# Multi-head attention with latent projections, then a routed low-rank feed-forward layer

A Trainium2 kernel in raw Bass, and a series of changes to it. Each change is traced through the code, then its result is given.

The kernel runs eight groups of four heads, and each head passes through four windows made of two kinds of attention and two halves of the sequence. SP issues the loads, the PE does every matmul and transpose into PSUM, ACT makes exponentials and high parts, the DVE makes row maxima, low parts and output sums, and Pool does rotary additions and low parts of weights. Operands are split into a high and a low part, and `mm3` forms a product from three matmuls. The pieces listed by `pieces_of`, which are projections, value transposes and output tiles, are fitted between attention blocks and share `bankX` and `scores[1][:, 1, :]`. Only counting semaphores order the engines: `x_ready` marks a piece in PSUM, `x_free` and `rope_raw` mark a bank read out, and `rope_half`, `rope_cos`, `rope_sum`, `rope_hi` and `rope_lo` follow each rotation.

## The inputs

The reference program's inputs, by name, type and shape:

~~~text
L0_attn_hidden_states: float32 [1, 1024, 512]
L0_attn_w_q: float32 [512, 4096]
L0_attn_w_k: float32 [512, 1024]
L0_attn_w_v: float32 [512, 1024]
L0_attn_w_o: float32 [4096, 512]
L0_attn_w_lq: float32 [512, 128]
L0_attn_w_lk: float32 [128, 4096]
L0_attn_w_lv: float32 [512, 4096]
L0_attn_w_lo: float32 [4096, 512]
L0_ffn_W: float32 [512, 512]
L0_ffn_b: float32 [512]
L0_ffn_A: float32 [8, 16, 512]
L0_ffn_B: float32 [8, 512, 16]
L0_ffn_router_W: float32 [8, 512]
L0_ffn_router_b: float32 [8]
~~~

## The kernel

This version passes the check below. Parts that the changes do not touch are left out, as marked.

~~~python
from contextlib import ExitStack
import numpy as np
import concourse.bass as bass
from concourse import mybir
F32 = mybir.dt.float32
F32R = mybir.dt.float32r
ALU = mybir.AluOpType
ACT = mybir.ActivationFunctionType
AX = mybir.AxisListType
P = 128
S, D = 1024, 512
H, KVH, HD = 32, 8, 128
E, R, O = 8, 16, 512
GROUP = H // KVH
NT, ND = S // P, D // P
CH = 512
TPC = CH // P
HALF = HD // 2
THETA = 10000.0
SCALE = 1.0 / float(np.sqrt(HD))
EPS = 1e-5
LORA_SCALING = 32 / 16
Q_START, Q_STOP = 34 + 72 + 1, S - 1
MASKED = -3.0e38
RING = 3
WINDOWS = [(0, 0), (0, 1), (1, 0), (1, 1)]
NW = len(WINDOWS)
BLOCKS = [TPC * (c + 1) for _, c in WINDOWS]
BLOCK0 = [sum(BLOCKS[:w]) for w in range(NW)]
BPH = sum(BLOCKS)
TILE_SLOTS = [[0, 1, 1, 2], [1, 2, 4, 6], [0, 0, 1, 1], [3, 4, 5, 6]]
def pieces_of(w, hh, more):
    next_group = more and hh == GROUP - 1
    if w == 0:
        return {0: ("LK", 0), 1: ("LK", 1), 3: ("LV", 0)}
    if w == 1:
        return {0: ("LV", 1), 1: ("OUT1", 0), 2: ("OUT1", 1), 3: ("LVT", 0), 5: ("LVT", 1), 6: ("OUT1", 2),
                7: ("OUT1", 3)}
    if w == 2:
        ahead = {0: ("K", 0), 1: ("K", 1), 2: ("V", 0)} if next_group else {}
        return {**ahead, 3: ("Q", 0)} if more else {}
    ahead = {0: ("Q", 1)} if more else {}
    if next_group:
        ahead.update({1: ("V", 1), 2: ("VT", 0), 3: ("VT", 1)})
    slots = (4, 5, 6, 7) if hh == GROUP - 1 else (2, 4, 5, 7)
    return {**ahead, **{s: ("OUT0", n) for n, s in enumerate(slots)}}
ROPE = ("Q", "K", "LK")
# ... lines 48 to 58 left out
X_AT, XPG, FREE_AT, FREES_PER_GROUP = number_pieces()
X_BEFORE = 10
FREES_BEFORE = 6
ROPES_BEFORE = 4
ROPES_PER_GROUP = 2 * (2 * GROUP + 1)
VTS_PER_GROUP = 2 * (GROUP + 1)
LOADS_BEFORE = 6
LOADS_PER_GROUP = 5 * GROUP + 2
C_T, C_PV, C_OS, C_OL = 1, 3, 2, 1
# ... lines 68 to 71 left out
def attn_ffn_kernel(nc, x_in, w_q, w_k, w_v, w_o, w_lq, w_lk, w_lv, w_out_latent, W, b, A, B, router_W, router_b,
                    cos_in, sin_in, mask_in, ident_in, pick_in,
                    averaged_in, out, inverses):
    with ExitStack() as ctx:
        def sb(name, shape, dt=F32):
            return ctx.enter_context(nc.sbuf_tensor(name, shape, dt))
        def pair(name, shape):
            return sb(name + "_hi", shape, F32R), sb(name + "_lo", shape, F32R)
        def sem(name):
            return ctx.enter_context(nc.semaphore(name))
# ... lines 82 to 88 left out
        QT = pair("QT", [P, 2, S])
        KT = pair("KT", [P, S])
        LKT = pair("LKT", [P, S])
        V = pair("V", [P, NT, HD])
        LV = pair("LV", [P, NT, HD])
        vT = sb("vT", [P, S])
        probs = [sb(f"probs{c}", [P, p_offset(c, TPC)]) for c in range(2)]
        PT = pair("PT", [P, 2, CH])
        PTD = pair("PTD", [P, 2 * P])
        OT = pair("OT", [P, 2, S])
# ... lines 99 to 115 left out
        std = inv_b[:, 0, 192:192 + 4 * NT].rearrange("p (n i) -> p n i", i=NT)
        scores = [ctx.enter_context(nc.psum_tensor(f"scores{i}", [P, 2, CH], F32)) for i in range(2)]
        bankT = [ctx.enter_context(nc.psum_tensor(f"bankT{i}", [P, CH], F32)) for i in range(2)]
        bankO = ctx.enter_context(nc.psum_tensor("bankO", [P, CH], F32))
        bankX = ctx.enter_context(nc.psum_tensor("bankX", [P, CH], F32))
        banksX = [bankX[:, :], scores[1][:, 1, :]]
        x_loaded, w_loaded = [sem("x_loaded0"), sem("x_loaded1")], [sem("w_loaded0"), sem("w_loaded1")]
        consts_loaded = sem("consts_loaded")
        ident_loaded, ffn_loaded, router_loaded = sem("ident_loaded"), sem("ffn_loaded"), sem("router_loaded")
        out_stored = sem("out_stored")
        scored, transposed, pv_done, x_ready = sem("scored"), sem("transposed"), sem("pv_done"), sem("x_ready")
        row_maxed, pt_lo, x_free, o_scaled, inverted = (sem("row_maxed"), sem("pt_lo"), sem("x_free"),
                                                        sem("o_scaled"), sem("inverted"))
        dve_step, act_step = sem("dve_step"), sem("act_step")
        exped, pt_hi, w_hi, rope_hi, o_hi, v_hi = (sem("exped"), sem("pt_hi"), sem("w_hi"), sem("rope_hi"),
                                                   sem("o_hi"), sem("v_hi"))
        inverses_stored, inverses_loaded = sem("inverses_stored"), sem("inverses_loaded")
        rope_raw, rope_half, rope_cos = sem("rope_raw"), sem("rope_half"), sem("rope_cos")
        rope_sum, rope_lo, o_lo, w_lo, cleared = (sem("rope_sum"), sem("rope_lo"), [sem("o_lo0"), sem("o_lo1")], sem("w_lo"),
                                                  sem("cleared"))
        xn_made, xt_ready, xt_hi, xt_lo = sem("xn_made"), sem("xt_ready"), sem("xt_hi"), sem("xt_lo")
        f_ready, f_hi, f_lo, f_free = sem("f_ready"), sem("f_hi"), sem("f_lo"), sem("f_free")
        f_chain, mask_made, score_seen = sem("f_chain"), sem("mask_made"), sem("score_seen")
        xt_used, y_ready, y_added, y_biased = sem("xt_used"), sem("y_ready"), sem("y_added"), sem("y_biased")
        f32 = lambda ap: ap.bitcast(F32)
        def block_no(g, hh, w, j):
            return (g * GROUP + hh) * BPH + BLOCK0[w] + j
# ... lines 143 to 148 left out
        def n_piece(g, hh, w, s):
            skipped = 8 if isinstance(g, int) and g == KVH - 1 and (hh, w) == (GROUP - 1, NW - 1) else 0
            return g * XPG + (X_BEFORE + X_AT[hh, w, s] + 1 - skipped)
        def n_free(g, hh, w, s):
            skipped = 4 if isinstance(g, int) and g == KVH - 1 and (hh, w) == (GROUP - 1, NW - 1) else 0
            return g * FREES_PER_GROUP + (FREES_BEFORE + FREE_AT[hh, w, s] + 1 - skipped)
        def piece_bank(hh, w, s, more):
            return (sorted(pieces_of(w, hh, more)).index(s) + (w == 1)) % 2 if w in (1, 3) else 0
        def bank_x_taken(eng, g, hh, w, s, last):
            bank = piece_bank(hh, w, s, not (last and hh == GROUP - 1))
            ahead = [(h2, w2, s2, name) for h2, w2, more in windows(g, last) for s2, name in
                     sorted(pieces_of(w2, h2, more).items())
                     if (h2, w2, s2) < (hh, w, s) and piece_bank(h2, w2, s2, more) == bank]
            if bank and not (ahead and ahead[-1][:2] == (hh, w)):
                eng.wait_ge(row_maxed, tiles_made(g, hh, w))
                return
            if not ahead:
                eng.wait_ge(x_free, g * FREES_PER_GROUP + FREES_BEFORE)
                return
            h2, w2, s2, (name, n) = ahead[-1]
            if name in ROPE:
                eng.wait_ge(rope_raw, rope_no(g, h2, name, n) + 1)
            else:
                eng.wait_ge(x_free, n_free(g, h2, w2, s2))
        def rope_no(g, hh, name, n):
            base = g * ROPES_PER_GROUP + (ROPES_BEFORE + 4 * hh)
            return base + {"LK": 0, "K": 2, "Q": 4 if hh == GROUP - 1 else 2}[name] + n
        def vt_no(g, hh, name, n):
            return g * VTS_PER_GROUP + (2 + 2 * hh + {"LVT": 0, "VT": 2}[name] + n)
# ... lines 178 to 187 left out
        def windows(g, last):
            for hh in range(GROUP):
                for w in range(NW):
                    yield hh, w, not (last and hh == GROUP - 1)
        def ring_slot(hh, w, j):
            ahead = sum(BLOCKS[k] - 1 for k in range(w)) + j
            return None if j == BLOCKS[w] - 1 else ahead % 2
        def pt_place(half, hh, w, j):
            slot = ring_slot(hh, w, j)
            if slot is None:
# ... lines 198 to 211 left out
        WT = [h[:, :, :].rearrange("p a b -> p (a b)").rearrange("p (k n) -> p k n", k=ND) for h in QT]
        AT = [h[:, 0:CH].rearrange("p (k n) -> p k n", k=ND) for h in LKT]
        BT = [h[:, 0:O] for h in KT]
# ... lines 215 to 223 left out
        N_JOBS = ND + 3
        block = ctx.enter_context(nc.Block())
        @block.sync
        def _(sp):
            def load_x(half):
                tiles = slice(half * TPC, (half + 1) * TPC)
                sp.dma_start(acc[:, tiles, :], x_in[0, half * CH:(half + 1) * CH, :].rearrange("(i p) d -> p i d", p=P))\
                    .then_inc(x_loaded[half], 16)
            def load(no, slot, src):
                if not (isinstance(no, int) and no < 2):
                    sp.wait_ge(w_lo, no - 1)
                width = CH if len(src.shape) == 3 or src.shape[1] == CH else HD
                place = stage[:, slot, 0:width]
# ... lines 237 to 239 left out
            def columns(w, at):
                return w[:, bass.ds(at, HD)].rearrange("(k p) n -> p k n", p=P)
# ... lines 242 to 246 left out
            for place, src in ((cos, cos_in), (sin, sin_in), (vT, mask_in)):
                sp.dma_start(place[:, :], src).then_inc(consts_loaded, 16)
            for no, src in enumerate((columns(w_lq, 0), columns(w_v, 0), w_lk[:, 0:HD], columns(w_lv, 0))):
                load(no + 2, no % 2, src)
            def spread_inverses(g, hh, w):
                unit, c = unit_no(g, hh, w), WINDOWS[w][1]
                sp.wait_ge(inverted, unit + 1)
                sp.dma_start(inverses[w % 2].rearrange("(p t) -> p t", p=P), rinv[:, c, :]).then_inc(inverses_stored, 16)
                sp.wait_ge(inverses_stored, 16 * (unit + 1))
                sp.wait_ge(o_scaled, unit - 1 + C_OS)
                sp.dma_start(inv_b[:, w % 2, :], inverses[w % 2].rearrange("(a n) -> a n", a=1).broadcast_to([P, CH]))\
                    .then_inc(inverses_loaded, 16)
            def group_of_heads(g, last):
                for hh in range(GROUP):
                    more = not (last and hh == GROUP - 1)
                    here = (g * GROUP + hh) * HD
                    after = (g * GROUP + hh + 1) * HD
                    def fetch(name, src):
                        no = load_no(g, hh, name)
                        load(no, load_no(0, hh, name) % 2, src)
# ... lines 267 to 274 left out
                    if not more:
                        for k, src in enumerate((w_o[bass.ds(here, HD), :], w_out_latent[bass.ds(here, HD), :])):
                            load(load_no(g, hh, "Wk") + k, (load_no(0, hh, "Wk") + k) % 2, src)
                        spread_inverses(g, hh, 1)
                        sp.wait_ge(rope_lo, rope_no(g, hh, "LK", 1) + 1)
                        for k, table in enumerate((cos, sin)):
                            sp.dma_start(table[:, :].rearrange("p (k n) -> p k n", k=2),
                                         W[2 * k * P:2 * (k + 1) * P, :].rearrange("(k p) n -> p k n", p=P))\
                                .then_inc(ffn_loaded, 16)
                        sp.dma_start(rw_raw, router_W).then_inc(ffn_loaded, 16)
                        sp.wait_ge(x_ready, n_piece(g, hh, 1, 5))
                        sp.dma_start(A_raw, A.rearrange("e r d -> (e r) d")).then_inc(ffn_loaded, 16)
                        for k in range(ND):
                            sp.dma_start(B_raw[:, k, :].rearrange("p (e r) -> p e r", e=E),
                                         B[:, k * P:(k + 1) * P, :].rearrange("e p r -> p e r")).then_inc(ffn_loaded, 16)
                        spread_inverses(g, hh, 2)
                        sp.wait_ge(transposed, n_transposed(g, hh, 2, BLOCKS[2] - 1))
                        sp.dma_start(bias, b.rearrange("(a n) -> a n", a=1).broadcast_to([P, D]))\
                            .then_inc(router_loaded, 16)
                        sp.dma_start(r_bias, router_b.rearrange("(a n) -> a n", a=1).broadcast_to([P, E]))\
                            .then_inc(router_loaded, 16)
                        sp.dma_start(pick, pick_in).then_inc(router_loaded, 16)
                        sp.dma_start(averaged, averaged_in).then_inc(router_loaded, 16)
                        spread_inverses(g, hh, 3)
                        continue
                    spread_inverses(g, hh, 1)
                    if hh == GROUP - 1:
                        fetch("Wo", w_o[bass.ds(here, HD), :])
                    fetch("Wlo", w_out_latent[bass.ds(here, HD), :])
                    spread_inverses(g, hh, 2)
                    fetch("Wlk", w_lk[:, bass.ds(after, HD)])
                    fetch("Wlv", columns(w_lv, after))
                    spread_inverses(g, hh, 3)
            for g in range(KVH):
                group_of_heads(g, g == KVH - 1)
            for i in range(NT):
                sp.wait_ge(y_added, NT + i + 1)
                sp.dma_start(out[0, i * P:(i + 1) * P, :], acc[:, i, :]).then_inc(out_stored, 16)
            sp.wait_ge(out_stored, 16 * NT)
        @block.tensor
        def _(pe):
            def mm3(place, left, right, start, stop):
                pe.matmul(place, left[1], right[0], start=start, stop=False)
                pe.matmul(place, left[0], right[1], start=False, stop=False)
                return pe.matmul(place, left[0], right[0], start=False, stop=stop)
            def both(pair_, *index):
                return [h[index] for h in pair_]
            ALL = slice(None)
            def normalised_transpose(made, i):
# ... lines 324 to 329 left out
                mm.then_inc(xt_ready, 1)
            def project(weights, n, bank=0, place=None):
                for k in range(ND):
                    mm = mm3(banksX[bank] if place is None else place, both(weights, ALL, k, ALL), both(xnT, ALL, k, slice(n * CH, n * CH + CH)),
                             k == 0, k == ND - 1)
                return mm
            def value_transposes(n, bank=0):
                for i in range(TPC):
                    mm = pe.transpose(banksX[bank][:, i * P:(i + 1) * P],
                                      vT[:, (n * TPC + i) * P:(n * TPC + i + 1) * P], ident[:, :])
                return mm
# ... lines 341 to 359 left out
            def transpose_block(g, hh, w, j):
                c = WINDOWS[w][1]
                no = block_no(g, hh, w, j)
                if not (isinstance(no, int) and no < 2):
                    pe.wait_ge(pt_lo, no - 1)
                for t in range(max(0, j - TPC * c), TPC):
                    if j == 0:
                        pe.wait_ge(exped, tiles_made(g, hh, w) - TPC + t + 1)
                    at = p_offset(c, t) + j * P
                    mm = pe.transpose(bankT[j % 2][:, t * P:(t + 1) * P],
                                      probs[c][:, at:at + P], ident[:, :])
                mm.then_inc(transposed, 1)
# ... lines 372 to 384 left out
            def piece(g, hh, w, s, name, n):
                bank_x_taken(pe, g, hh, w, s, g_last[0])
                bank = piece_bank(hh, w, s, not (g_last[0] and hh == GROUP - 1))
                if name == "LK":
                    pe.wait_ge(w_lo, n_latent_load(g, hh, "Wlk"))
                    mm = mm3(bankX[:, :], both(Wlk, ALL, ALL), both(lqT, ALL, slice(n * CH, n * CH + CH)), True, True)
                elif name == "LV":
                    pe.wait_ge(w_lo, n_latent_load(g, hh, "Wlv"))
                    mm = project(Wlv, n, bank)
                elif name in ("LVT", "VT"):
                    mm = value_transposes(n, bank)
                elif name == "Q":
                    pe.wait_ge(w_lo, load_no(g, hh, "Wq") + 1)
                    mm = project(Wq, n, bank)
                elif name == "K":
                    pe.wait_ge(w_lo, load_no(g, hh, "Wk") + 1)
                    mm = project(Wk, n, bank)
                elif name == "V":
                    pe.wait_ge(w_lo, load_no(g, hh, "Wv") + 1)
                    mm = project(Wv, n, bank)
                elif name == "OUT0":
                    pe.wait_ge(w_lo, out_weights(g, hh, g_last[0]))
                    pe.wait_ge(o_lo[0], n_out_low(g, hh, 1))
                    mm = out_tile(0, n, bank)
                else:
                    pe.wait_ge(o_lo[1], n_out_low(g, hh, 0) - 1)
                    mm = out_tile(1, n, bank)
                mm.then_inc(x_ready, 1)
# ... lines 413 to 428 left out
            def out_weights(g, hh, last):
                if last and hh == GROUP - 1:
                    return load_no(g, hh, "Wk") + 2
                return load_no(g, hh, "Wlo") + 1
            def group_of_heads(g, last):
                g_last[0] = last
                for hh, w, more in windows(g, last):
                    nw, nhh = (w + 1) % NW, hh + (w == NW - 1)
                    def next_transposes(j):
                        if nhh < GROUP:
                            transpose_block(g, nhh, nw, j)
                        elif more:
                            transpose_block(g + 1, 0, 0, j)
                    for s in range(BLOCKS[w]):
                        if more or w < NW - 1:
                            for t in range(TPC):
                                if TILE_SLOTS[w][t] != s:
                                    continue
                                no = tiles_made(g, hh, w) + t
                                if t == 0 and w in (1, 2):
                                    pe.wait_ge(rope_lo, rope_no(g, hh, "LK", w - 1) + 1)
                                if t == 0 and w == 3:
                                    pe.wait_ge(rope_lo, rope_no(g, hh, "Q", 0) + 1)
                                if t == 0 and w == 0:
                                    pe.wait_ge(rope_lo, rope_no(g, hh, "LK", 0))
                                if t == 1 and w == 0:
                                    pe.wait_ge(x_free, g * FREES_PER_GROUP + FREES_BEFORE if hh == 0 else
                                               n_free(g, hh - 1, 3, 7))
                                if t == 1 and w == 2:
                                    pe.wait_ge(x_free, n_free(g, hh, 1, 7))
                                score_tile(no, t % 2, nhh, WINDOWS[nw][0], WINDOWS[nw][1], t)
                        if s in pieces_of(w, hh, more):
                            piece(g, hh, w, s, *pieces_of(w, hh, more)[s])
                        if w == NW - 1 and not more and s < N_JOBS:
                            ffn_transpose(s)
                        if s + 2 < BLOCKS[w]:
                            transpose_block(g, hh, w, s + 2)
                        if s == 0 and w in (0, 2):
                            if w == 2:
                                pe.wait_ge(x_free, n_free(g, hh, 1, 5))
                            elif hh == 0:
                                pe.wait_ge(x_free, g * FREES_PER_GROUP + FREES_BEFORE)
                        if s == BLOCKS[w] - 1:
                            next_transposes(0)
                        pv_block(g, hh, w, s)
                    next_transposes(1)
# ... lines 475 to 480 left out
            for n in range(2):
                for x, weights in enumerate(places):
                    if n == 0:
                        pe.wait_ge(w_lo, x + 1)
                        pe.wait_ge(xt_lo, TPC)
                    elif x == 0:
                        pe.wait_ge(xt_lo, NT)
                    if n:
                        pe.wait_ge(*((rope_raw, x + 1) if x < 2 else (x_free, x - 1)))
                    project(weights, n, place=four[x]).then_inc(x_ready, 1)
                    if n == 0 and x < 2:
                        normalised_transpose(0, TPC + 2 * x)
                        normalised_transpose(0, TPC + 2 * x + 1)
            pe.wait_ge(rope_raw, 4)
            pe.wait_ge(rope_lo, 2)
            for t in range(TPC):
                if t == 1:
                    pe.wait_ge(x_free, 3)
                score_tile(t, t % 2, 0, 0, 0, t)
            for n in range(2):
                pe.wait_ge(x_free, 4)
                value_transposes(n, n).then_inc(x_ready, 1)
            transpose_block(0, 0, 0, 0)
            transpose_block(0, 0, 0, 1)
            for g in range(KVH):
                group_of_heads(g, g == KVH - 1)
            for n in range(TPC):
                pe.wait_ge(x_free, n_free(KVH - 1, GROUP - 1, 3, 7) + n - 1)
                if n == 0:
                    pe.wait_ge(o_lo[1], 2 * H + C_OL)
                out_tile(1, n, n % 2).then_inc(x_ready, 1)
            def tail_tile(i):
                if i == 0:
                    pe.wait_ge(pt_lo, H * BPH)
                    pe.wait_ge(router_loaded, 16 * 4)
                    pe.wait_ge(x_free, n_free(KVH - 1, GROUP - 1, 3, 7) + TPC)
                normalised_transpose(NT, i)
                for k in range(ND):
# ... lines 519 to 553 left out
            for i in range(NT):
                if i % TPC == 0:
                    pe.wait_ge(f_lo, N_JOBS + 2 + i // TPC)
                rows = slice(i * P, (i + 1) * P)
                mm3(y_bank(NT + i), both(tT, ALL, rows), BT, True, True).then_inc(y_ready, 1)
        @block.scalar
        def _(act):
            def copy(place, src):
                return act.activation(place, src, ACT.Copy)
            def root(step, half):
                t = slice(half * TPC, (half + 1) * TPC)
                act.wait_ge(dve_step, 2 * step + 1)
                act.activation(std[:, 1, t], std[:, 0, t], ACT.Sqrt).then_inc(act_step, 1)
            def normalised_hi(made, tiles):
                for i in tiles:
                    act.wait_ge(xt_ready, made + i + 1)
                    copy(xnT[0][:, :, i * P:(i + 1) * P], bankT[i % 2][:, :].rearrange("p (k n) -> p k n", k=ND))\
                        .then_inc(xt_hi, 1)
# ... lines 572 to 601 left out
            def value_high(n_x, place, n, bank=0):
                act.wait_ge(x_ready, n_x)
                copy(place[:, n * TPC:(n + 1) * TPC, :], banksX[bank].rearrange("p (k n) -> p k n", k=TPC))\
                    .then_inc(v_hi, 1)
# ... lines 606 to 609 left out
            def block_hi(g, hh, w, j):
                no = block_no(g, hh, w, j)
                c = WINDOWS[w][1]
                if not (isinstance(no, int) and no == 0):
                    ahead = 2 if (j < 2 or j == BLOCKS[w] - 1) else 1
                    act.wait_ge(pv_done, no - ahead + C_PV)
                else:
                    act.wait_ge(cleared, 1)
                act.wait_ge(transposed, n_transposed(g, hh, w, j))
                copy(pt_place(0, hh, w, j), bankT[j % 2][:, block_columns(c, j):CH]).then_inc(pt_hi, 1)
            highs = [{(0, 3): ("LK", 0), (1, 0): ("LK", 1), (3, 1): ("Q", 0), (3, 3): ("Q", 1)} for _ in range(GROUP)]
            highs[GROUP - 1].update({(2, 3): ("K", 0), (3, 0): ("K", 1)})
            def group_of_heads(g, last):
                for hh, w, more in windows(g, last):
# ... lines 624 to 626 left out
                    for s in range(BLOCKS[w]):
# ... lines 628 to 653 left out
                        if (w, s) in highs[hh]:
                            name, n = highs[hh][w, s]
                            if (w, s) in ((0, 3), (2, 3), (3, 1)):
                                act.wait_ge(scored, tiles_made(g, hh, w))
                            if more or name == "LK":
                                place = {"LK": LKT[0][:, n * CH:(n + 1) * CH],
# ... lines 660 to 664 left out
                        if w == 1 and s == (4 if hh == GROUP - 1 else 1) and more:
                            act.wait_ge(x_ready, n_piece(g, hh, 0, 0))
                            fetched(g, hh, "Wq", Wq)
                        if w == 2 and s < 2:
                            if s == 0:
                                act.wait_ge(x_ready, n_piece(g, hh, 1, 7))
                            name, places = (("Wo", Wo), ("Wlo", Wlo))[s]
                            fetched(g, hh, name, places, load_no(0, hh, "Wk") + s if third else None)
# ... lines 673 to 675 left out
                    for j in range(2):
                        if nhh < GROUP:
                            block_hi(g, nhh, nw, j)
                        elif more:
                            block_hi(g + 1, 0, 0, j)
                    act.wait_ge(x_ready, n_piece(g, hh, *((0, 0) if c == 0 else (1, 7))))
                    act.wait_ge(o_scaled, unit_no(g, hh, w) + 1 + C_OS)
                    copy(OT[0][:, kind, c * CH:(c + 1) * CH], o_raw[:, w % 2, :]).then_inc(o_hi, 1)
            weights_hi(0, 0, 1, Wq)
# ... lines 685 to 694 left out
            def first_latent(n):
                act.wait_ge(x_ready, 3 + 4 * n)
                copy(lqT[0][:, n * CH:(n + 1) * CH], four[2]).then_inc(v_hi, 1)
            normalised_hi(0, range(TPC, TPC + 2))
            weights_hi(3, 1, 2, Wv)
# ... lines 700 to 712 left out
            first_high(3)
            weights_hi(5, 1, 3, Wlv)
            for n in range(2):
                value_high(9 + n, V[0], n, n)
            block_hi(0, 0, 0, 0)
            block_hi(0, 0, 0, 1)
            for g in range(KVH):
                group_of_heads(g, g == KVH - 1)
            for half in range(2):
                root(2 + half, half)
                normalised_hi(NT, range(half * TPC, (half + 1) * TPC))
            act.wait_ge(f_free, 1)
            act.activation(soft[:, 2, :], soft[:, 0, :], ACT.Exp, bias=soft[:, 1, 0:1], scale=1.0,
                           accum_out=soft[:, 1, 1:2]).then_inc(act_step, 1)
            for n in range(2):
                act.wait_ge(f_free, 2 + n)
                copy(tT[0][:, n * CH:(n + 1) * CH], o_raw[:, n, :]).then_inc(f_hi, 1)
        @block.vector
        def _(dve):
            def statistics(step, half):
                tiles = range(half * TPC, (half + 1) * TPC)
                for i in tiles:
# ... lines 735 to 741 left out
                t = slice(tiles[0], tiles[-1] + 1)
                dve.tensor_scalar(std[:, 0, t], mv[:, t, 1], EPS, None, ALU.add).then_inc(dve_step, 1)
            def inverse_std(step, half):
                t = slice(half * TPC, (half + 1) * TPC)
                dve.wait_ge(act_step, step + 1)
# ... lines 747 to 758 left out
            def normalise(made, i):
# ... lines 760 to 763 left out
                dve.tensor_scalar(o_raw[:, i % 2, :], acc[:, i, :], mv[:, i, 0:1], std[:, 2, i:i + 1],
                                  ALU.subtract, ALU.mult).then_inc(xn_made, 1)
            def normalised_lo(made, i):
                dve.wait_ge(xt_hi, made + i + 1)
                rows = slice(i * P, (i + 1) * P)
                dve.tensor_tensor(xnT[1][:, :, rows], bankT[i % 2][:, :].rearrange("p (k n) -> p k n", k=ND),
                                  f32(xnT[0][:, :, rows]), ALU.subtract).then_inc(xt_lo, 1)
# ... lines 771 to 777 left out
                                         ALU.add, ALU.min, nmax[:, c, t:t + 1]).then_inc(row_maxed, 1)
            def block_lo(g, hh, w, j):
                c = WINDOWS[w][1]
                dve.wait_ge(pt_hi, block_no(g, hh, w, j) + 1)
                dve.tensor_tensor(pt_place(1, hh, w, j), bankT[j % 2][:, block_columns(c, j):CH],
                                  f32(pt_place(0, hh, w, j)), ALU.subtract).then_inc(pt_lo, 1)
            def rotate(no, slot, n, place=None):
                half = n if place is None else place
                if not (isinstance(no, int) and no < 2):
                    dve.wait_ge(rope_sum, no - 1)
                dve.wait_ge(rope_raw, no + 1)
                t = slice(n * CH, (n + 1) * CH)
                dve.tensor_tensor(rot_half[0:HALF, half, :], rot[HALF:HD, slot, :], sin[HALF:HD, t], ALU.mult)
                dve.tensor_tensor(rot_half[HALF:HD, half, :], rot[0:HALF, slot, :], sin[0:HALF, t], ALU.mult)\
                    .then_inc(rope_half, 1)
            def value_copy(n_x, n, bank=0):
                dve.wait_ge(x_ready, n_x)
                dve.tensor_copy(vT[:, n * CH:(n + 1) * CH], banksX[bank]).then_inc(x_free, 1)
            def value_lo(n_v, places, n, bank=0):
                dve.wait_ge(v_hi, n_v)
                rows = slice(n * TPC, (n + 1) * TPC)
                dve.tensor_tensor(places[1][:, rows, :], banksX[bank].rearrange("p (k n) -> p k n", k=TPC),
                                  f32(places[0][:, rows, :]), ALU.subtract).then_inc(x_free, 1)
            def add_out(n_x, n_taken, i, bank=0):
                dve.wait_ge(x_ready, n_x)
                dve.wait_ge(x_free, n_taken - 1)
                dve.tensor_tensor(acc[:, i, :], banksX[bank], acc[:, i, :], ALU.add).then_inc(x_free, 1)
            def piece(g, hh, w, s, name, n, bank):
                n_x = n_piece(g, hh, w, s)
                if name in ROPE:
                    rotate(rope_no(g, hh, name, n), rope_no(0, hh, name, n) % RING, n)
                elif name in ("V", "LV"):
                    value_copy(n_x, n, bank)
                elif name in ("VT", "LVT"):
                    value_lo(vt_no(g, hh, name, n) + 3, V if name == "VT" else LV, n, bank)
                else:
                    add_out(n_x, n_free(g, hh, w, s), n + (TPC if name == "OUT1" else 0), bank)
# ... lines 815 to 829 left out
            def scale_out(g, hh, w):
# ... lines 831 to 835 left out
                dve.tensor_tensor(o_raw[:, w % 2, :].rearrange("p (t q) -> p t q", q=P),
                                  bankO[:, :].rearrange("p (t q) -> p t q", q=P),
                                  inv_b[:, w % 2, :].rearrange("p (q t) -> p t q", q=P), ALU.mult).then_inc(o_scaled, 1)
            def out_low(g, hh, w):
                kind, c = WINDOWS[w]
# ... lines 841 to 844 left out
            def group_of_heads(g, last):
                for hh, w, more in windows(g, last):
                    nw, nhh = (w + 1) % NW, hh + (w == NW - 1)
                    c = WINDOWS[w][1]
                    for s in range(BLOCKS[w]):
                        if s == 0:
                            dve.wait_ge(exped, tiles_made(g, hh, w))
                            dve.reciprocal(rinv[:, c, :], rsum[:, c, :]).then_inc(inverted, 1)
                        if more or w < NW - 1:
                            for t in range(TPC):
                                if TILE_SLOTS[w][t] == s:
                                    if t == 0:
                                        dve.wait_ge(transposed, block_no(g, hh, w, 0) + C_T)
                                    row_max(tiles_made(g, hh, w) + t, t % 2, WINDOWS[nw][1], t)
                        here = pieces_of(w, hh, more)
                        if s in here and here[s][0] not in ("LK", "K"):
                            piece(g, hh, w, s, *here[s], piece_bank(hh, w, s, more))
                        if s + 2 < BLOCKS[w]:
                            block_lo(g, hh, w, s + 2)
                        if w == NW - 1 and not more and s < N_JOBS:
                            ffn_low(s)
                        if here.get(s - 1, ("", 0))[0] in ("LK", "K"):
                            piece(g, hh, w, s - 1, *here[s - 1], piece_bank(hh, w, s - 1, more))
                    for j in range(2):
                        if j == 1:
                            scale_out(g, hh, w)
                        if nhh < GROUP:
                            block_lo(g, nhh, nw, j)
                        elif more:
                            block_lo(g + 1, 0, 0, j)
                    if c == 0:
                        out_low(g, hh, w)
            dve.sem_inc(o_scaled, C_OS)
            dve.sem_inc(o_lo[0], C_OL)
            dve.wait_ge(x_loaded[0], 16)
            statistics(0, 0)
            inverse_std(0, 0)
            normalise(0, 0)
            normalise(0, 1)
            for i in range(TPC):
                normalised_lo(0, i)
                if i < 2:
                    normalise(0, i + 2)
            dve.wait_ge(x_loaded[1], 16)
            statistics(1, 1)
            inverse_std(1, 1)
# ... lines 891 to 894 left out
            def latent_lo(n):
                dve.wait_ge(v_hi, n + 1)
                dve.tensor_tensor(lqT[1][:, n * CH:(n + 1) * CH], four[2], f32(lqT[0][:, n * CH:(n + 1) * CH]),
                                  ALU.subtract).then_inc(x_free, 1)
            normalised_lo(0, 4)
            normalised_lo(0, 5)
            rotate(0, 0, 0, 0)
            normalise(0, 6)
            normalise(0, 7)
            normalised_lo(0, 6)
            normalised_lo(0, 7)
            rotate(1, 1, 0, 1)
            latent_lo(0)
            dve.wait_ge(mask_made, 1)
            value_copy(4, 0, 1)
            rotate(2, 2, 1, 0)
            rotate(3, 0, 1, 1)
            latent_lo(1)
            value_copy(8, 1, 1)
            for t in range(TPC):
                row_max(t, t % 2, 0, t)
            for n in range(2):
                value_lo(3 + n, V, n, n)
            block_lo(0, 0, 0, 0)
            block_lo(0, 0, 0, 1)
            for g in range(KVH):
                group_of_heads(g, g == KVH - 1)
            def last_add(n):
                add_out(n_piece(KVH - 1, GROUP - 1, 3, 7) + n + 1, n_free(KVH - 1, GROUP - 1, 3, 7) + n + 1, TPC + n, n % 2)
            def add_y(n):
                i = n % NT
                dve.wait_ge(y_ready, n + 1)
                dve.wait_ge(*((y_biased, i + 1) if n < NT else (y_added, i + 1)))
                dve.tensor_tensor(acc[:, i, :], four[n % 4], acc[:, i, :], ALU.add).then_inc(y_added, 1)
            dve.wait_ge(x_free, n_free(KVH - 1, GROUP - 1, 3, 7))
            statistics(2, 0)
            last_add(0)
# ... lines 932 to 940 left out
            normalise(NT, 3)
            dve.wait_ge(x_free, n_free(KVH - 1, GROUP - 1, 3, 7) + TPC)
            statistics(3, 1)
            normalised_lo(NT, 2)
# ... lines 945 to 952 left out
            dve.wait_ge(xt_used, NT)
            dve.tensor_scalar(xsum, bankX[:, 0:ND], 1.0 / (Q_STOP - Q_START), None, ALU.mult).then_inc(f_lo, 1)
            add_y(TPC - 1)
            dve.wait_ge(f_ready, N_JOBS + 2)
            link(dve.tensor_tensor(soft[:, 0, :], bankT[0][:, 0:E], r_bias, ALU.add))
            link(dve.tensor_reduce(soft[:, 1, 2:3], soft[:, 0, :], AX.X, ALU.max))
            dve.tensor_scalar(soft[:, 1, 0:1], soft[:, 1, 2:3], -1.0, None, ALU.mult).then_inc(f_free, 1)
            dve.wait_ge(act_step, 5)
            link(dve.reciprocal(soft[:, 1, 3:4], soft[:, 1, 1:2]))
# ... lines 962 to 964 left out
            for n, src in enumerate((bankO, bankT[1])):
                dve.wait_ge(f_ready, N_JOBS + 1 + 2 * n)
                dve.tensor_scalar(o_raw[:, n, :], src[:, :], soft[:, 4, 1:2], None, ALU.mult).then_inc(f_free, 1)
            for n in range(2):
                dve.wait_ge(f_hi, ND + 3 + n)
# ... lines 970 to 973 left out
        @block.gpsimd
        def _(pool):
            def subtract(place, src, hi):
                return pool.tensor_tensor(place, src, f32(hi), ALU.subtract)
            def rope_add(no, slot, n, place=None):
                half = n if place is None else place
                pool.wait_ge(rope_half, no + 1)
                pool.tensor_tensor(rot[:, slot, :], rot[:, slot, :], cos[:, chunk(n)], ALU.mult).then_inc(rope_cos, 1)
                pool.wait_ge(rope_cos, no + 1)
                pool.tensor_tensor(rot[:, slot, :], rot[:, slot, :], rot_half[:, half, :], ALU.add).then_inc(rope_sum, 1)
            def rope_low(no, slot, places, at):
                pool.wait_ge(rope_hi, no + 1)
                subtract(places[1][at], rot[:, slot, :], places[0][at]).then_inc(rope_lo, 1)
            def weights_low(no, slot, places):
                pool.wait_ge(w_hi, no + 1)
                src = stage[:, slot, 0:HD if places is Wlk else CH]
                if len(places[0].shape) == 3:
                    subtract(places[1][:, :, :], src.rearrange("p (k n) -> p k n", k=ND), places[0][:, :, :])\
                        .then_inc(w_lo, 1)
                else:
                    subtract(places[1][:, :], src, places[0][:, :]).then_inc(w_lo, 1)
# ... lines 995 to 999 left out
            ALL = slice(None)
            def chunk(n):
                return slice(n * CH, (n + 1) * CH)
            def out_low(g, hh, w):
                kind, c = WINDOWS[w]
                pool.wait_ge(o_hi, unit_no(g, hh, w) + 1)
                at = (ALL, kind, chunk(c))
                subtract(OT[1][at], o_raw[:, w % 2, :], OT[0][at]).then_inc(o_lo[1], 1)
            def group_of_heads(g, last):
                for hh, w, more in windows(g, last):
                    if w == 0:
                        ropes(g, hh, "LK", LKT, lambda n: (ALL, chunk(n)))
                        if more and hh == GROUP - 1:
                            for name, places in (("Wk", Wk), ("Wv", Wv)):
                                weights_low(load_no(g, hh, name), load_no(0, hh, name) % 2, places)
                    if w == 1 and more:
                        weights_low(load_no(g, hh, "Wq"), load_no(0, hh, "Wq") % 2, Wq)
                    if w == 1:
                        out_low(g, hh, w)
                    if w == 2:
                        no, at = ((load_no(g, hh, "Wo"), load_no(0, hh, "Wo")) if more else
                                  (load_no(g, hh, "Wk"), load_no(0, hh, "Wk")))
                        for k, places in enumerate((Wo, Wlo)):
                            weights_low(no + k, (at + k) % 2, places)
                    q_at = lambda n: (ALL, (hh + 1) % 2, chunk(n))
                    if w == 2 and more:
                        k_no = [(rope_no(g, hh, "K", n), rope_no(0, hh, "K", n) % RING) for n in range(2)]
                        if hh == GROUP - 1:
                            rope_add(*k_no[0], 0)
                            rope_add(*k_no[1], 1)
                            rope_low(*k_no[0], KT, (ALL, chunk(0)))
                        rope_add(rope_no(g, hh, "Q", 0), rope_no(0, hh, "Q", 0) % RING, 0)
                        if hh == GROUP - 1:
                            rope_low(*k_no[1], KT, (ALL, chunk(1)))
                    if w == 3 and more:
                        rope_low(rope_no(g, hh, "Q", 0), rope_no(0, hh, "Q", 0) % RING, QT, q_at(0))
                        rope_add(rope_no(g, hh, "Q", 1), rope_no(0, hh, "Q", 1) % RING, 1)
                        rope_low(rope_no(g, hh, "Q", 1), rope_no(0, hh, "Q", 1) % RING, QT, q_at(1))
                        for name, places in (("Wlk", Wlk), ("Wlv", Wlv)):
                            weights_low(load_no(g, hh, name), load_no(0, hh, name) % 2, places)
                    if w == 3:
                        out_low(g, hh, w)
# ... lines 1042 to 1050 left out
            for p in range(ROPES_BEFORE):
                n = p // 2
                rope_add(p, p % RING, n, p % 2)
                rope_low(p, p % RING, (QT, KT)[p % 2], ((ALL, 0, chunk(n)), (ALL, chunk(n)))[p % 2])
            weights_low(4, 0, Wlk)
            weights_low(5, 1, Wlv)
            for g in range(KVH):
                group_of_heads(g, g == KVH - 1)
            pool.wait_ge(router_loaded, 16 * 4)
            for i in range(NT):
                pool.wait_ge(xn_made, NT + i + 1)
                pool.tensor_tensor(acc[:, i, :], acc[:, i, :], bias, ALU.add).then_inc(y_biased, 1)
_INS = ["L0_attn_hidden_states", "L0_attn_w_q", "L0_attn_w_k", "L0_attn_w_v", "L0_attn_w_o", "L0_attn_w_lq",
        "L0_attn_w_lk", "L0_attn_w_lv", "L0_attn_w_lo", "L0_ffn_W", "L0_ffn_b", "L0_ffn_A", "L0_ffn_B",
        "L0_ffn_router_W", "L0_ffn_router_b"]
def shape_constants():
    inv_freq = (1.0 / THETA ** (np.arange(0, HD, 2, dtype=np.float32) / HD)).astype(np.float32)
    freqs = np.outer(np.arange(S, dtype=np.float32), inv_freq).astype(np.float32)
    cos = np.tile(np.cos(freqs).T, (2, 1)).astype(np.float32)
# ... lines 1070 to 1077 left out
def kernel(**inputs):
# ... lines 1079 to 1086 left out
    for name, a in arrays.items():
        args.append(nc.dram_tensor(name, a.shape, mybir.dt.from_np(a.dtype), kind="ExternalInput").ap())
    args.append(nc.dram_tensor("out", (1, S, D), F32, kind="ExternalOutput").ap())
    args.append(nc.dram_tensor("inverses", (2, CH), F32, kind="Internal").ap())
# ... lines 1091 to 1094 left out
~~~

## The check

Each version is built for the chip and then run in the instruction-level simulator with its race detector on. The run must end, and the outputs must be finite and agree with the reference within bounds. A version can fail by a data race (a PSUM bank conflict among them), a semaphore race, a deadlock, NaN or inf, wrong values, a read of memory that it has not written, or a refusal by the build. The simulator fills memory that was never written with NaN and refuses most reads of bytes that still belong to an earlier tile.

## Change 1, to the kernel above

~~~diff
--- before.py
+++ after.py
@@ -486,12 +486,17 @@
                     elif x == 0:
                         pe.wait_ge(xt_lo, NT)
                     if n:
-                        pe.wait_ge(*((rope_raw, x + 1) if x < 2 else (x_free, x - 1)))
+                        if x < 2:
+                            pe.wait_ge(rope_raw, x + 1)
+                            pe.wait_ge(rope_half, x + 1)
+                        else:
+                            pe.wait_ge(x_free, x - 1)
                     project(weights, n, place=four[x]).then_inc(x_ready, 1)
                     if n == 0 and x < 2:
                         normalised_transpose(0, TPC + 2 * x)
                         normalised_transpose(0, TPC + 2 * x + 1)
             pe.wait_ge(rope_raw, 4)
+            pe.wait_ge(rope_half, 4)
             pe.wait_ge(rope_lo, 2)
             for t in range(TPC):
                 if t == 1:
~~~

The PE now also waits on `rope_half`, before the second-half `project` calls into `four[0]` and `four[1]` and again, at 4, before the first `score_tile` calls. Two things are to be checked: whether the DVE can reach `rotate(0)` to `rotate(3)` without PE work queued behind these waits, and whether the `rope_sum` increments that `rotate(2)` and `rotate(3)` need can arrive while the PE is held.

With `n == 1` and `x == 0` the PE already waits for `xt_lo` at `NT`, which is 8. The eighth increment is `normalised_lo(0, 7)`, and `rotate(0, 0, 0, 0)` stands ahead of it on the DVE, whose queue is strict FIFO by the Trainium skill's page "PSUM — Partial Sum Buffer". `rotate(1, 1, 0, 1)` comes next there; with `no < 2` it needs only `rope_raw` 2, which the PE's preceding line also awaits. With `x == 3` the PE waits for `x_free` 2, from `value_copy(4, 0, 1)`, the call just before `rotate(2, 2, 1, 0)`. `rope_raw` 4 then covers the last two rotations, so no later PE work is needed.

`rotate(2)` and `rotate(3)` need `rope_sum` 1 and 2. Pool raises them in `rope_add(0)` and `rope_add(1)`, behind `rope_half` 1 and 2, which exist. `rope_low(1)`, the source of `rope_lo` 2, follows both additions in Pool's program. `pe.wait_ge(rope_lo, 2)` already stood at this PE position with no instruction between, so both sums come from work issued earlier. `rope_half` reaches 4.

Verdict: it passes the check.

Result: the version passed the check.

## Change 2, on top of change 1

This one passes the check and is taken as given; some later changes start from it.

~~~diff
--- before.py
+++ after.py
@@ -153,7 +153,7 @@
             skipped = 4 if isinstance(g, int) and g == KVH - 1 and (hh, w) == (GROUP - 1, NW - 1) else 0
             return g * FREES_PER_GROUP + (FREES_BEFORE + FREE_AT[hh, w, s] + 1 - skipped)
         def piece_bank(hh, w, s, more):
-            return (sorted(pieces_of(w, hh, more)).index(s) + (w == 1)) % 2 if w in (1, 3) else 0
+            return sorted(pieces_of(w, hh, more)).index(s) % 2 if w in (1, 3) else 0
         def bank_x_taken(eng, g, hh, w, s, last):
             bank = piece_bank(hh, w, s, not (last and hh == GROUP - 1))
             ahead = [(h2, w2, s2, name) for h2, w2, more in windows(g, last) for s2, name in
@@ -168,6 +168,7 @@
             h2, w2, s2, (name, n) = ahead[-1]
             if name in ROPE:
                 eng.wait_ge(rope_raw, rope_no(g, h2, name, n) + 1)
+                eng.wait_ge(rope_half, rope_no(g, h2, name, n) + 1)
             else:
                 eng.wait_ge(x_free, n_free(g, h2, w2, s2))
         def rope_no(g, hh, name, n):
@@ -305,8 +306,9 @@
                     fetch("Wlk", w_lk[:, bass.ds(after, HD)])
                     fetch("Wlv", columns(w_lv, after))
                     spread_inverses(g, hh, 3)
-            for g in range(KVH):
-                group_of_heads(g, g == KVH - 1)
+            with sp.Fori(0, KVH - 1) as g:
+                group_of_heads(g, False)
+            group_of_heads(KVH - 1, True)
             for i in range(NT):
                 sp.wait_ge(y_added, NT + i + 1)
                 sp.dma_start(out[0, i * P:(i + 1) * P, :], acc[:, i, :]).then_inc(out_stored, 16)
@@ -786,14 +788,14 @@
                 dve.wait_ge(pt_hi, block_no(g, hh, w, j) + 1)
                 dve.tensor_tensor(pt_place(1, hh, w, j), bankT[j % 2][:, block_columns(c, j):CH],
                                   f32(pt_place(0, hh, w, j)), ALU.subtract).then_inc(pt_lo, 1)
-            def rotate(no, slot, n, place=None):
+            def rotate(no, n, bank, place=None):
                 half = n if place is None else place
                 if not (isinstance(no, int) and no < 2):
                     dve.wait_ge(rope_sum, no - 1)
                 dve.wait_ge(rope_raw, no + 1)
                 t = slice(n * CH, (n + 1) * CH)
-                dve.tensor_tensor(rot_half[0:HALF, half, :], rot[HALF:HD, slot, :], sin[HALF:HD, t], ALU.mult)
-                dve.tensor_tensor(rot_half[HALF:HD, half, :], rot[0:HALF, slot, :], sin[0:HALF, t], ALU.mult)\
+                dve.tensor_tensor(rot_half[0:HALF, half, :], bank[HALF:HD, :], sin[HALF:HD, t], ALU.mult)
+                dve.tensor_tensor(rot_half[HALF:HD, half, :], bank[0:HALF, :], sin[0:HALF, t], ALU.mult)\
                     .then_inc(rope_half, 1)
             def value_copy(n_x, n, bank=0):
                 dve.wait_ge(x_ready, n_x)
@@ -810,7 +812,7 @@
             def piece(g, hh, w, s, name, n, bank):
                 n_x = n_piece(g, hh, w, s)
                 if name in ROPE:
-                    rotate(rope_no(g, hh, name, n), rope_no(0, hh, name, n) % RING, n)
+                    rotate(rope_no(g, hh, name, n), n, banksX[bank])
                 elif name in ("V", "LV"):
                     value_copy(n_x, n, bank)
                 elif name in ("VT", "LVT"):
@@ -868,8 +870,8 @@
                             block_lo(g, hh, w, s + 2)
                         if w == NW - 1 and not more and s < N_JOBS:
                             ffn_low(s)
-                        if here.get(s - 1, ("", 0))[0] in ("LK", "K"):
-                            piece(g, hh, w, s - 1, *here[s - 1], piece_bank(hh, w, s - 1, more))
+                        if s in here and here[s][0] in ("LK", "K"):
+                            piece(g, hh, w, s, *here[s], piece_bank(hh, w, s, more))
                     for j in range(2):
                         if j == 1:
                             scale_out(g, hh, w)
@@ -903,17 +905,17 @@
                                   ALU.subtract).then_inc(x_free, 1)
             normalised_lo(0, 4)
             normalised_lo(0, 5)
-            rotate(0, 0, 0, 0)
+            rotate(0, 0, four[0], 0)
             normalise(0, 6)
             normalise(0, 7)
             normalised_lo(0, 6)
             normalised_lo(0, 7)
-            rotate(1, 1, 0, 1)
+            rotate(1, 0, four[1], 1)
             latent_lo(0)
             dve.wait_ge(mask_made, 1)
             value_copy(4, 0, 1)
-            rotate(2, 2, 1, 0)
-            rotate(3, 0, 1, 1)
+            rotate(2, 1, four[0], 0)
+            rotate(3, 1, four[1], 1)
             latent_lo(1)
             value_copy(8, 1, 1)
             for t in range(TPC):
@@ -922,8 +924,9 @@
                 value_lo(3 + n, V, n, n)
             block_lo(0, 0, 0, 0)
             block_lo(0, 0, 0, 1)
-            for g in range(KVH):
-                group_of_heads(g, g == KVH - 1)
+            with dve.Fori(0, KVH - 1) as g:
+                group_of_heads(g, False)
+            group_of_heads(KVH - 1, True)
             def last_add(n):
                 add_out(n_piece(KVH - 1, GROUP - 1, 3, 7) + n + 1, n_free(KVH - 1, GROUP - 1, 3, 7) + n + 1, TPC + n, n % 2)
             def add_y(n):
@@ -982,9 +985,10 @@
                 return pool.tensor_tensor(place, src, f32(hi), ALU.subtract)
             def rope_add(no, slot, n, place=None):
                 half = n if place is None else place
-                pool.wait_ge(rope_half, no + 1)
+                pool.wait_ge(rope_raw, no + 1)
                 pool.tensor_tensor(rot[:, slot, :], rot[:, slot, :], cos[:, chunk(n)], ALU.mult).then_inc(rope_cos, 1)
                 pool.wait_ge(rope_cos, no + 1)
+                pool.wait_ge(rope_half, no + 1)
                 pool.tensor_tensor(rot[:, slot, :], rot[:, slot, :], rot_half[:, half, :], ALU.add).then_inc(rope_sum, 1)
             def rope_low(no, slot, places, at):
                 pool.wait_ge(rope_hi, no + 1)
@@ -1059,8 +1063,9 @@
                 rope_low(p, p % RING, (QT, KT)[p % 2], ((ALL, 0, chunk(n)), (ALL, chunk(n)))[p % 2])
             weights_low(4, 0, Wlk)
             weights_low(5, 1, Wlv)
-            for g in range(KVH):
-                group_of_heads(g, g == KVH - 1)
+            with pool.Fori(0, KVH - 1) as g:
+                group_of_heads(g, False)
+            group_of_heads(KVH - 1, True)
             pool.wait_ge(router_loaded, 16 * 4)
             for i in range(NT):
                 pool.wait_ge(xn_made, NT + i + 1)
~~~

## Change 3, on top of change 2

~~~diff
--- before.py
+++ after.py
@@ -509,8 +509,9 @@
                 value_transposes(n, n).then_inc(x_ready, 1)
             transpose_block(0, 0, 0, 0)
             transpose_block(0, 0, 0, 1)
-            for g in range(KVH):
-                group_of_heads(g, g == KVH - 1)
+            with pe.Fori(0, KVH - 1) as g:
+                group_of_heads(g, False)
+            group_of_heads(KVH - 1, True)
             for n in range(TPC):
                 pe.wait_ge(x_free, n_free(KVH - 1, GROUP - 1, 3, 7) + n - 1)
                 if n == 0:
@@ -723,8 +724,9 @@
                 value_high(9 + n, V[0], n, n)
             block_hi(0, 0, 0, 0)
             block_hi(0, 0, 0, 1)
-            for g in range(KVH):
-                group_of_heads(g, g == KVH - 1)
+            with act.Fori(0, KVH - 1) as g:
+                group_of_heads(g, False)
+            group_of_heads(KVH - 1, True)
             for half in range(2):
                 root(2 + half, half)
                 normalised_hi(NT, range(half * TPC, (half + 1) * TPC))
@@ -985,10 +987,9 @@
                 return pool.tensor_tensor(place, src, f32(hi), ALU.subtract)
             def rope_add(no, slot, n, place=None):
                 half = n if place is None else place
-                pool.wait_ge(rope_raw, no + 1)
+                pool.wait_ge(rope_half, no + 1)
                 pool.tensor_tensor(rot[:, slot, :], rot[:, slot, :], cos[:, chunk(n)], ALU.mult).then_inc(rope_cos, 1)
                 pool.wait_ge(rope_cos, no + 1)
-                pool.wait_ge(rope_half, no + 1)
                 pool.tensor_tensor(rot[:, slot, :], rot[:, slot, :], rot_half[:, half, :], ALU.add).then_inc(rope_sum, 1)
             def rope_low(no, slot, places, at):
                 pool.wait_ge(rope_hi, no + 1)
@@ -1063,9 +1064,8 @@
                 rope_low(p, p % RING, (QT, KT)[p % 2], ((ALL, 0, chunk(n)), (ALL, chunk(n)))[p % 2])
             weights_low(4, 0, Wlk)
             weights_low(5, 1, Wlv)
-            with pool.Fori(0, KVH - 1) as g:
-                group_of_heads(g, False)
-            group_of_heads(KVH - 1, True)
+            for g in range(KVH):
+                group_of_heads(g, g == KVH - 1)
             pool.wait_ge(router_loaded, 16 * 4)
             for i in range(NT):
                 pool.wait_ge(xn_made, NT + i + 1)
~~~

PE and ACT now run the first `KVH - 1` groups in `Fori`, Pool returns to a Python loop, and `rope_add` waits on `rope_half` before its cosine multiply. Two things are to be checked: whether the PE and ACT wait thresholds and buffer slots formed from register `g` match the unrolled ones, and whether the later `rope_add` start leaves `rotate`'s `rope_sum` waits free of a cycle.

`n_piece`, `n_free`, `rope_no` and `block_no` are each `g` times a constant plus a constant. The `skipped` terms of the first two need an integer `g` of 7, and the loop covers 0 to 6. `transpose_block` drops its `pt_lo` wait only below block 2, and `block_hi` drops `pv_done` only at block 0. Blocks 0 and 1 are issued before the loop with integers, and the body starts at block 2. A group adds 18 ropes, a multiple of `RING`, and 22 loads, an even number. `ring_slot` has no `g`, and a head uses 20 of its places. Thresholds and slots match.

`rope_add(no)` waits for `rope_half` at `no + 1`, which `rotate(no)` raises. `rotate(no)` waits for `rope_sum` at `no - 1`, the additions up to `no - 2`. Each step goes to a lower number, down to rotations 0 and 1, which skip that wait. Pool's addition already stood behind the same `rope_half`, and in the printed lines only Pool waits on `rope_cos`, so the delayed multiply adds no dependency between engines. Pool's Python loop puts the integers 0 to 7 into the same formulas. There is no cycle.

Verdict: it passes the check.

Result: the version passed the check.

## Change 4, to the kernel above

~~~diff
--- before.py
+++ after.py
@@ -977,9 +977,10 @@
                 return pool.tensor_tensor(place, src, f32(hi), ALU.subtract)
             def rope_add(no, slot, n, place=None):
                 half = n if place is None else place
-                pool.wait_ge(rope_half, no + 1)
+                pool.wait_ge(rope_raw, no + 1)
                 pool.tensor_tensor(rot[:, slot, :], rot[:, slot, :], cos[:, chunk(n)], ALU.mult).then_inc(rope_cos, 1)
                 pool.wait_ge(rope_cos, no + 1)
+                pool.wait_ge(rope_half, no + 1)
                 pool.tensor_tensor(rot[:, slot, :], rot[:, slot, :], rot_half[:, half, :], ALU.add).then_inc(rope_sum, 1)
             def rope_low(no, slot, places, at):
                 pool.wait_ge(rope_hi, no + 1)
@@ -1054,8 +1055,9 @@
                 rope_low(p, p % RING, (QT, KT)[p % 2], ((ALL, 0, chunk(n)), (ALL, chunk(n)))[p % 2])
             weights_low(4, 0, Wlk)
             weights_low(5, 1, Wlv)
-            for g in range(KVH):
-                group_of_heads(g, g == KVH - 1)
+            with pool.Fori(0, KVH - 1) as g:
+                group_of_heads(g, False)
+            group_of_heads(KVH - 1, True)
             pool.wait_ge(router_loaded, 16 * 4)
             for i in range(NT):
                 pool.wait_ge(xn_made, NT + i + 1)
~~~

`rope_add` now starts its in-place cosine multiply of `rot` after `rope_raw` and waits on `rope_half` only before the add, and Pool runs its first groups in `Fori`. Two things are to be checked: whether `rotate` has finished reading `rot[:, slot, :]` before Pool overwrites it, and whether Pool's semaphore thresholds and `RING` slots stay right when `g` is a register.

`rope_add` multiplies `rot[:, slot, :]` in place on all 128 partitions. `rotate` reads `rot[HALF:HD, slot, :]`, then `rot[0:HALF, slot, :]`, and only its second instruction raises `rope_half`. For the first rope both use slot 0: Pool runs `rope_add(0, 0, 0, 0)` and the DVE runs `rotate(0, 0, 0, 0)`. Both wait for `rope_raw` at 1, so one increment releases both. The `rope_half` wait now stands after `rope_cos`, behind the multiply it would have to hold back. The engines run in parallel and synchronize only through semaphores, as the Trainium skill's page "Trainium Architecture — The Big Picture" states. The DVE may still have `normalised_lo(0, 4)` and `normalised_lo(0, 5)` ahead of its rotation, so Pool can write `rot` before the DVE's first read, and `rot_half` would receive values already scaled by the cosine.

Pool's thresholds are linear in `g`. A group has 18 ropes, a multiple of `RING`, and 22 loads, an even number, so the `Fori` loop keeps counts and slots. The unordered write to `rot` comes earlier, in the `ROPES_BEFORE` loop, and the same order recurs at every rope.

Verdict: it fails with a data race.

Result: the version failed with a data race.

~~~text
RaceCondition: Single-core race (core 0)
WRITE(rot) without proper synchronization with prior op READ(rot) which is DVE instruction #42, but this WRITE is only synchronized with DVE instructions through #38.
Prior Instruction I-21698 : DVE TensorTensor wait:S[rope_raw]>=1 out=[dt.float32@rot_half_set:[[1024, 64], [1, 512]]] in=[dt.float32@rot_set+98304:[[1536, 64], [1, 512]], dt.float32@sin_set+65536:[[1024, 64], [1, 512]]] op=AluOpType.mult 
Current Instruction I-27668 :  PL TensorTensor wait:S[rope_raw]>=1 out=[dt.float32@rot_set:[[1536, 128], [1, 512]]] in=[dt.float32@rot_set:[[1536, 128], [1, 512]], dt.float32@cos_set:[[1024, 128], [1, 512]]] op=AluOpType.mult  update:S[rope_cos]++1
~~~

## Change 5, on top of change 2

~~~diff
--- before.py
+++ after.py
@@ -509,8 +509,9 @@
                 value_transposes(n, n).then_inc(x_ready, 1)
             transpose_block(0, 0, 0, 0)
             transpose_block(0, 0, 0, 1)
-            for g in range(KVH):
-                group_of_heads(g, g == KVH - 1)
+            with pe.Fori(0, KVH - 1) as g:
+                group_of_heads(g, False)
+            group_of_heads(KVH - 1, True)
             for n in range(TPC):
                 pe.wait_ge(x_free, n_free(KVH - 1, GROUP - 1, 3, 7) + n - 1)
                 if n == 0:
@@ -723,8 +724,9 @@
                 value_high(9 + n, V[0], n, n)
             block_hi(0, 0, 0, 0)
             block_hi(0, 0, 0, 1)
-            for g in range(KVH):
-                group_of_heads(g, g == KVH - 1)
+            with act.Fori(0, KVH - 1) as g:
+                group_of_heads(g, False)
+            group_of_heads(KVH - 1, True)
             for half in range(2):
                 root(2 + half, half)
                 normalised_hi(NT, range(half * TPC, (half + 1) * TPC))
~~~

PE and ACT now run the first `KVH - 1` groups in a `Fori` loop and the last group separately. Two things are to be checked: whether every PE and ACT threshold formed from register `g`, including those with `isinstance` tests, equals its unrolled value, and whether `g_last` and the slots of `ring_slot` and `load_no` hold for every iteration the single traced body serves.

`n_piece` and `n_free` subtract 8 and 4 only for an integer `g` of 7 in window 3 of the last head; the loop gives `g` the values 0 to 6. `transpose_block` omits its wait only for `no < 2` and `block_hi` only for `no == 0`. Those blocks run before the loop with integers, and the body begins at block 2. In `bank_x_taken` the first piece of group 0 waits for `x_free` at 6, which two `latent_lo`, two `value_copy` and two `value_lo` calls supply. `X_BEFORE` is 10, for eight projections and two value transposes. These register thresholds equal their unrolled values.

`g_last[0]` is set to `last` as the body is traced: False for the loop, where all seven groups have the same pieces, then True before the last group is traced. `ring_slot` uses only `w` and `j`, and a head fills 3 + 7 + 3 + 7 = 20 of its places, an even number. `load_no(0, hh, name) % 2` fits every group because `LOADS_PER_GROUP` is 22. `piece_bank` uses no `g`. The one body therefore addresses the right buffers in every iteration.

Verdict: it passes the check.

Result: the version passed the check.

## Change 6, to the kernel above

~~~diff
--- before.py
+++ after.py
@@ -153,7 +153,7 @@
             skipped = 4 if isinstance(g, int) and g == KVH - 1 and (hh, w) == (GROUP - 1, NW - 1) else 0
             return g * FREES_PER_GROUP + (FREES_BEFORE + FREE_AT[hh, w, s] + 1 - skipped)
         def piece_bank(hh, w, s, more):
-            return (sorted(pieces_of(w, hh, more)).index(s) + (w == 1)) % 2 if w in (1, 3) else 0
+            return sorted(pieces_of(w, hh, more)).index(s) % 2 if w in (1, 3) else 0
         def bank_x_taken(eng, g, hh, w, s, last):
             bank = piece_bank(hh, w, s, not (last and hh == GROUP - 1))
             ahead = [(h2, w2, s2, name) for h2, w2, more in windows(g, last) for s2, name in
@@ -305,8 +305,9 @@
                     fetch("Wlk", w_lk[:, bass.ds(after, HD)])
                     fetch("Wlv", columns(w_lv, after))
                     spread_inverses(g, hh, 3)
-            for g in range(KVH):
-                group_of_heads(g, g == KVH - 1)
+            with sp.Fori(0, KVH - 1) as g:
+                group_of_heads(g, False)
+            group_of_heads(KVH - 1, True)
             for i in range(NT):
                 sp.wait_ge(y_added, NT + i + 1)
                 sp.dma_start(out[0, i * P:(i + 1) * P, :], acc[:, i, :]).then_inc(out_stored, 16)
@@ -917,8 +918,9 @@
                 value_lo(3 + n, V, n, n)
             block_lo(0, 0, 0, 0)
             block_lo(0, 0, 0, 1)
-            for g in range(KVH):
-                group_of_heads(g, g == KVH - 1)
+            with dve.Fori(0, KVH - 1) as g:
+                group_of_heads(g, False)
+            group_of_heads(KVH - 1, True)
             def last_add(n):
                 add_out(n_piece(KVH - 1, GROUP - 1, 3, 7) + n + 1, n_free(KVH - 1, GROUP - 1, 3, 7) + n + 1, TPC + n, n % 2)
             def add_y(n):
@@ -1054,8 +1056,9 @@
                 rope_low(p, p % RING, (QT, KT)[p % 2], ((ALL, 0, chunk(n)), (ALL, chunk(n)))[p % 2])
             weights_low(4, 0, Wlk)
             weights_low(5, 1, Wlv)
-            for g in range(KVH):
-                group_of_heads(g, g == KVH - 1)
+            with pool.Fori(0, KVH - 1) as g:
+                group_of_heads(g, False)
+            group_of_heads(KVH - 1, True)
             pool.wait_ge(router_loaded, 16 * 4)
             for i in range(NT):
                 pool.wait_ge(xn_made, NT + i + 1)
~~~

Window 1's pieces swap their alternation between `bankX` and `scores[1][:, 1, :]` in `piece_bank`, and SP, DVE and Pool run the first `KVH - 1` groups in `Fori`. Two things are to be checked: whether the waits in `bank_x_taken` and before `score_tile` still protect both banks under the swapped order, and whether thresholds and slots formed from register `g` match the engines still unrolled.

Window 1 now puts slots 0, 2, 5 and 7 on `bankX` and slots 1, 3 and 6 on `scores[1][:, 1, :]`. All seven change parity together, so each piece keeps its predecessor within the window and waits for that piece's `x_free`, raised by `value_copy`, `add_out`, or `value_lo` behind `v_hi`. On entry `LV` 1 finds `LV` 0 on `bankX` and waits for its `x_free`. `("OUT1", 0)` finds no piece of its window and waits for `row_maxed`; the transposes of window 1's block 0, issued earlier, had waited for `exped` on all four tiles. On exit `K` 0 or `Q` 0 finds `("OUT1", 3)`, and `score_tile` with `t == 1` in window 2 waits for `n_free(g, hh, 1, 7)`, past slot 6. Both banks are protected.

The thresholds are linear in `g`, and the `skipped` terms need the integer 7, which is still traced as an integer. The `no < 2` tests never apply inside groups, since loads start at 6 and ropes at 4. A group has 22 loads and 18 ropes, divisible by 2 and `RING`. Looped and unrolled engines agree.

Verdict: it passes the check.

Result: the version passed the check.

## Change 7, on top of change 6

~~~diff
--- before.py
+++ after.py
@@ -503,8 +503,9 @@
                 value_transposes(n, n).then_inc(x_ready, 1)
             transpose_block(0, 0, 0, 0)
             transpose_block(0, 0, 0, 1)
-            for g in range(KVH):
-                group_of_heads(g, g == KVH - 1)
+            with pe.Fori(0, KVH - 1) as g:
+                group_of_heads(g, False)
+            group_of_heads(KVH - 1, True)
             for n in range(TPC):
                 pe.wait_ge(x_free, n_free(KVH - 1, GROUP - 1, 3, 7) + n - 1)
                 if n == 0:
@@ -717,8 +718,9 @@
                 value_high(9 + n, V[0], n, n)
             block_hi(0, 0, 0, 0)
             block_hi(0, 0, 0, 1)
-            for g in range(KVH):
-                group_of_heads(g, g == KVH - 1)
+            with act.Fori(0, KVH - 1) as g:
+                group_of_heads(g, False)
+            group_of_heads(KVH - 1, True)
             for half in range(2):
                 root(2 + half, half)
                 normalised_hi(NT, range(half * TPC, (half + 1) * TPC))
~~~

PE and ACT now run the first `KVH - 1` groups in `Fori`, with the last group traced separately, so all five engines loop. Two things are to be checked: whether the PE and ACT thresholds from `n_piece`, `n_free` and `block_no` hold with a register `g`, and whether banks, `PT` slots and `stage` slots repeat identically from one group to the next.

`block_no` is `(g * GROUP + hh) * BPH` plus an offset, 96 blocks per group, and `n_piece` and `n_free` are linear in `g` too. Without `K` 0, `K` 1, `V` 0, `Q` 0, `Q` 1, `V` 1, `VT` 0 and `VT` 1 the last head lacks eight pieces, four of them counted by `x_free`. These are the 8 and 4 in `skipped`, used only for the integer 7, outside the loop. The `no < 2` and `no == 0` exceptions concern blocks 0 and 1, issued before the loop. The thresholds hold for 0 to 6.

`piece_bank` depends on `hh`, `w`, `s` and `more`, and `more` is True throughout the seven looped groups. At the seam the first `LK` finds `ahead` empty and waits for `g * FREES_PER_GROUP + FREES_BEFORE`, every release of the group before. `ring_slot` places 20 blocks per head, so each head starts again on slot 0 of `PT` after ending on slot 1. `LOADS_PER_GROUP` is 22, so `load_no(0, hh, name) % 2` names the same `stage` slot in each group. The single body fits every iteration.

Verdict: it passes the check.

Result: the version passed the check.

## Change 8, on top of change 2

~~~diff
--- before.py
+++ after.py
@@ -153,7 +153,7 @@
             skipped = 4 if isinstance(g, int) and g == KVH - 1 and (hh, w) == (GROUP - 1, NW - 1) else 0
             return g * FREES_PER_GROUP + (FREES_BEFORE + FREE_AT[hh, w, s] + 1 - skipped)
         def piece_bank(hh, w, s, more):
-            return sorted(pieces_of(w, hh, more)).index(s) % 2 if w in (1, 3) else 0
+            return (sorted(pieces_of(w, hh, more)).index(s) + (w == 1)) % 2 if w in (1, 3) else 0
         def bank_x_taken(eng, g, hh, w, s, last):
             bank = piece_bank(hh, w, s, not (last and hh == GROUP - 1))
             ahead = [(h2, w2, s2, name) for h2, w2, more in windows(g, last) for s2, name in
@@ -509,8 +509,9 @@
                 value_transposes(n, n).then_inc(x_ready, 1)
             transpose_block(0, 0, 0, 0)
             transpose_block(0, 0, 0, 1)
-            for g in range(KVH):
-                group_of_heads(g, g == KVH - 1)
+            with pe.Fori(0, KVH - 1) as g:
+                group_of_heads(g, False)
+            group_of_heads(KVH - 1, True)
             for n in range(TPC):
                 pe.wait_ge(x_free, n_free(KVH - 1, GROUP - 1, 3, 7) + n - 1)
                 if n == 0:
@@ -723,8 +724,9 @@
                 value_high(9 + n, V[0], n, n)
             block_hi(0, 0, 0, 0)
             block_hi(0, 0, 0, 1)
-            for g in range(KVH):
-                group_of_heads(g, g == KVH - 1)
+            with act.Fori(0, KVH - 1) as g:
+                group_of_heads(g, False)
+            group_of_heads(KVH - 1, True)
             for half in range(2):
                 root(2 + half, half)
                 normalised_hi(NT, range(half * TPC, (half + 1) * TPC))
~~~

`piece_bank` again starts window 1 on `scores[1][:, 1, :]`, and PE and ACT run the first `KVH - 1` groups in `Fori`. Two things are to be checked: whether the `row_maxed`, `rope_half` and `x_free` waits protect both banks under this alternation while `rotate` reads PSUM directly, and whether PE and ACT thresholds and slots formed from register `g` equal the unrolled ones.

With `(w == 1)` added, window 1 puts slots 0, 2, 5 and 7 on `scores[1][:, 1, :]` and slots 1, 3 and 6 on `bankX`. `LV` 1 waits for `row_maxed` on its window's tiles; block 0's transposes, already issued, had waited for `exped` on all four. `("OUT1", 0)` finds `LV` 0 and waits for its `x_free`. Later pieces wait for the `x_free` of the piece before them in the bank. Then `K` 0 or `Q` 0 finds `("OUT1", 2)`, and `score_tile` with `t == 1` in window 2 waits for `n_free(g, hh, 1, 7)`. Ropes occur only in windows 0, 2 and 3, all on bank 0, and the next `bankX` piece after each one waits for its `rope_half`, raised after `rotate` has read. Both banks are protected.

`n_piece`, `n_free`, `rope_no` and `block_no` are linear in `g`, and `skipped` applies only to the integer 7. Blocks 0 and 1, the `isinstance` cases of `transpose_block` and `block_hi`, precede the loop. 18 ropes divide by `RING`, 22 loads by 2, and `ring_slot` has no `g`. PE and ACT values equal the unrolled ones.

Verdict: it passes the check.

Result: the version passed the check.
